# A change to a kernel

A Trainium2 kernel in raw Bass. Each change is traced through the code before it is run; then its result is given, and at the end why.

## The inputs

From the reference program:

~~~python
kernel_name = 'mk_prb_d1_jaxref_r4_5e4d83'
~~~

The reference program's inputs, by name, type and shape:

~~~text
L0_attn_x: float32 [2, 1024, 512]
L0_attn_Wq: float32 [512, 512]
L0_attn_Wk: float32 [512, 512]
L0_attn_Wv: float32 [512, 512]
L0_attn_Wg: float32 [512, 512]
L0_attn_Wo: float32 [512, 512]
L0_attn_gamma: float32 [512]
L0_attn_beta: float32 [512]
L0_ffn_up_kernel: float32 [512, 2048]
L0_ffn_up_bias: float32 [2048]
L0_ffn_down_kernel: float32 [2048, 512]
L0_ffn_down_bias: float32 [512]
~~~

## The kernel

This version passes the check below. Parts that the changes do not touch are left out, as marked.

~~~python
from contextlib import ExitStack
import numpy as np
import concourse.bass as bass
from concourse import mybir
from concourse.alu_op_type import AluOpType as ALU
F32 = mybir.dt.float32
F16 = mybir.dt.float16
BF16 = mybir.dt.bfloat16
I32 = mybir.dt.int32
U16 = mybir.dt.uint16
U8 = mybir.dt.uint8
ACT = mybir.ActivationFunctionType
AX = mybir.AxisListType
P = 128
B, L, D, H = 2, 1024, 512, 16
HD = D // H
F = 4 * D
DT, FT = D // P, F // P
HPT = P // HD
C = 32
TB = 256
TG = B * TB
G = L // TB
NT = TG // P
NCH, CB = TG // C, TB // C
EPS = 1e-5
WS = 1024.0
LEAST = 2.0 ** -28
QB = 32
QW = 1024
EXPONENT = 0x7F800000
MAIN = [("F", 0), ("W", 0), ("F", 1), ("F", 2), ("F", 3), ("A", 0), ("U", 0), ("F", 4), ("A", 1), ("U", 1),
        ("F", 5), ("C", 1), ("X", 0), ("F", 6), ("F", 7), ("A", 2), ("U", 2), ("F", 8), ("F", 9), ("A", 3),
        ("U", 3), ("F", 10), ("S", 0), ("F", 11), ("F", 12), ("F", 13), ("F", 14), ("F", 15), ("F", 16),
        ("Y", 0), ("Y", 1), ("Y", 2), ("Y", 3)]
FFN_ITEMS = ("F", "W")
BANK_TURN = [("Ad", 0), ("Al", 0), ("U", 0), ("Ad", 1), ("Al", 1), ("U", 1), ("Ad", 2), ("Al", 2), ("U", 2),
             ("Ad", 3), ("Al", 3), ("U", 3), ("Y", 0), ("Y", 1), ("Y", 2), ("Y", 3)]
FIRST = 0
DVE_STEPS = 67
def first(g):
    return isinstance(g, int) and g == FIRST
class Tally:
    def __init__(self, sem):
        self.sem, self.base, self.n = sem, 0, 0
    def at(self, base):
        self.base, self.n = base, 0
    def mark(self, instruction):
        self.n += 1
        instruction.then_inc(self.sem, 1)
    def now(self):
        return self.base + self.n
def layer_kernel(nc, x, Wq, Wk, Wv, Wg, Wo, gamma, beta, w_up, b_up, w_dn, b_dn, ident, masks, out):
    with ExitStack() as ctx:
        def sb(name, shape, dt):
            return ctx.enter_context(nc.sbuf_tensor(name, shape, dt))
        def sem(name):
            return ctx.enter_context(nc.semaphore(name))
        wT = sb("wT", [P, 4, 2, DT, D], F16)
        woT = sb("woT", [P, 2, DT, D], F16)
        wup = sb("wup", [P, DT, F], BF16)
        wdn = sb("wdn", [P, FT, D], BF16)
# ... lines 63 to 65 left out
        row = sb("row", [P, D], F32)
        idf = sb("idf", [P, P], F32)
# ... lines 68 to 71 left out
        nat = sb("nat", [P, NT, D], F32)
        hl = sb("hl", [P, NT, 2, D], F16)
# ... lines 74 to 77 left out
        xr = sb("xr", [P, 2, D], F32)
        xnT = sb("xnT", [P, 2, DT, TG], F16)
        xpT = sb("xpT", [P, 2, DT, TG], F16)
        ynT = sb("ynT", [P, 2, DT, TG], F16)
# ... lines 82 to 84 left out
        V = sb("V", [P, DT, TG], F32)
        A = sb("A", [P, DT, NCH, C], F32)
        S = sb("S", [P, DT, B, CB + 1, HD], F32)
        Stmp = sb("Stmp", [P, DT, B, HD], F32)
        suf = sb("suf", [P, 2 * TG], F32)
        Qd = sb("Qd", [P, 2, TG], F32)
# ... lines 91 to 95 left out
        KT = sb("KT", [P, 2, TG], F32)
        hid = sb("hid", [P, 2, TG], F32)
        hh = sb("hh", [P, 2, 2, TG], F16)
        qst = ynT[:, 0, :, :].rearrange("p a b -> p (a b)").bitcast(F32)
        qx = ynT[:, 1, :, :].rearrange("p a b -> p (a b)").bitcast(F32)
        qu = hid[:, :, :].rearrange("p a b -> p (a b)")
        q0 = hh[:, 0, :, :].rearrange("p a b -> p (a b)").bitcast(BF16)
        q1 = hh[:, 1, :, :].rearrange("p a b -> p (a b)").bitcast(BF16)
        q2 = xr[:, 0, :].bitcast(BF16)
        qb = xr[:, 1, :]
        acc = [ctx.enter_context(nc.psum_tensor(f"acc{j}", [P, D], F32)) for j in range(4)]
        two = [ctx.enter_context(nc.psum_tensor(f"two{j}", [P, D], F32)) for j in range(2)]
        gla = [ctx.enter_context(nc.psum_tensor(f"gla{j}", [P, D], F32)) for j in range(2)]
        proj_bank = [two[0], two[1], gla[0], gla[1]]
        x_in = sem("x_in")
        w_in = [sem(f"w_in{m}") for m in range(5)]
        c_in = sem("c_in")
        q_in = sem("q_in")
        res_in = [sem(f"res_in{i}") for i in range(2)]
        out_done = [sem(f"out_done{i}") for i in range(2)]
        xp_copied = sem("xp_copied")
        dve_step = sem("dve_step")
# ... lines 118 to 122 left out
        row_ok = sem("row_ok")
        c_ready = sem("c_ready")
        p_ready = sem("p_ready")
        q_ready = sem("q_ready")
        q_read = sem("q_read")
        ln_stat = sem("ln_stat")
        ln_ve = sem("ln_ve")
        ln_rstd = sem("ln_rstd")
        ln_norm = sem("ln_norm")
        ln_hi = sem("ln_hi")
        ln_lo = sem("ln_lo")
# ... lines 134 to 163 left out
        up_v = w_up.rearrange("(t p) (s n) -> t s p n", p=P, n=QW)
        dn_v = w_dn.rearrange("(s u p) n -> s p u n", p=P, u=QW // D)
        SLICES = [("up", t, s) for t in range(DT) for s in range(F // QW)] + [("dn", 0, s) for s in range(FT * D // QW)]
        def tile_of(dram, g, j):
            return dram[:, j // (NT // B), bass.ds(g, 1), j % (NT // B), :].rearrange("p a d -> p (a d)")
        def ln_index(kind, g):
            if kind == "y":
                return 2 * g + 2
            return 2 * g - 1
        def transposed_index(n):
            return n - 1 if isinstance(n, int) and n == 2 * G else n
        def bank_of(kind, dt):
            return gla[BANK_TURN.index((kind, dt)) % 2]
# ... lines 177 to 183 left out
        def _(sp):
            def load_x(g):
                for b in range(B):
                    sp.dma_start(nat[:, b * 2:b * 2 + 2, :],
                                 x_g[:, b, bass.ds(g, 1), :, :].rearrange("p a j d -> p (a j) d")).then_inc(x_in, 16)
            stages = [pre, k, q, V, A]
            load_x(0)
            sp.dma_start(idf[:], ident).then_inc(c_in, 16)
            sp.dma_start(Q8[:, 0, 0:64], masks).then_inc(c_in, 16)
            sp.dma_start(gam[:], gamma.rearrange("(t p) -> p t", p=P), allow_slow_non_contiguous=True).then_inc(c_in, 16)
            sp.dma_start(bet[:], beta.rearrange("(t p) -> p t", p=P), allow_slow_non_contiguous=True).then_inc(c_in, 16)
            sp.dma_start(bup[:], b_up.rearrange("(t p) -> p t", p=P), allow_slow_non_contiguous=True).then_inc(c_in, 16)
            sp.dma_start(row[:], b_dn.rearrange("(a d) -> a d", a=1).to_broadcast([P, D])).then_inc(c_in, 16)
            for m, w in enumerate((Wg, Wk, Wq, Wv, Wo)):
                dst = stages[m][:] if m < 4 else A[:].rearrange("p a b c -> p a (b c)")
                sp.dma_start(dst, w.rearrange("(t p) n -> p t n", p=P)).then_inc(w_in[m], 16)
            for n, (kind, t, s) in enumerate(SLICES):
                if n:
                    sp.wait_ge(q_read, n)
                src, dst = (up_v[t, s], qst) if kind == "up" else (dn_v[s], qst.rearrange("p (u n) -> p u n", n=D))
                sp.dma_start(dst, src).then_inc(q_in, 16)
                if n == 1:
                    sp.wait_ge(ln_lo, 4)
                    load_x(1)
            sp.wait_ge(hl_out, 4)
            sp.dma_start(xpT[:], xnT[:]).then_inc(xp_copied, 16)
            def outputs(g, more):
                for j in range(NT):
                    sp.wait_ge(comb, 4 * (g - 1) + j + 1)
                    sp.dma_start(tile_of(out_g, g - 1, j), xr[:, j % 2, :]).then_inc(out_done[j % 2], 16)
                    if j < 2:
                        sp.wait_ge(out_done[j], 32 * (g - 1) + 16)
                        sp.dma_start(xr[:, j, :], tile_of(x_g, g - 1, j + 2)).then_inc(res_in[j], 16)
                for j in range(2):
                    sp.wait_ge(out_done[j], 32 * g)
                    if more:
                        sp.dma_start(xr[:, j, :], tile_of(x_g, g, j)).then_inc(res_in[j], 16)
            sp.wait_ge(q_ready, len(SLICES))
            for j in range(2):
                sp.dma_start(xr[:, j, :], tile_of(x_g, 0, j)).then_inc(res_in[j], 16)
            with sp.Fori(1, G) as g:
                sp.wait_ge(ln_lo, 4 * (2 * g + 1))
                load_x((g + 1) % G)
                sp.wait_ge(up_mm, 16 * g)
                sp.dma_start(xpT[:], xnT[:]).then_inc(xp_copied, 16)
                outputs(g, True)
            outputs(G, False)
        @block.gpsimd
        def _(pool):
            nc.gpsimd.memset(eps[:], EPS).then_inc(p_ready, 1)
            nc.gpsimd.memset(half[:], -0.5).then_inc(p_ready, 1)
            def layer_norm(n):
                pool.wait_ge(ln_stat, 4 * n + 4)
                nc.gpsimd.tensor_tensor(ve[:], mv[:, :, 1], eps[:], ALU.add).then_inc(ln_ve, 1)
                pool.wait_ge(ln_ve, n + 1)
                nc.gpsimd.tensor_tensor(rstd[:], ve[:], half[:], ALU.pow).then_inc(ln_rstd, 1)
                for j in range(NT):
                    pool.wait_ge(ln_hi, 4 * n + j + 1)
                    nc.gpsimd.tensor_tensor(hl[:, j, 1, :], nat[:, j, :], hl[:, j, 0, :], ALU.subtract).then_inc(ln_lo, 1)
            def residual(g, j):
                pool.wait_ge(res_in[j % 2], 32 * (g - 1) + 16 * (j // 2) + 16)
                nc.gpsimd.tensor_tensor(xr[:, j % 2, :], xr[:, j % 2, :], row[:], ALU.add).then_inc(res_ok, 1)
            def main(g, ffn, rec):
                if ffn:
                    layer_norm(ln_index("y", g - 1))
                    for j in range(2):
                        residual(g, j)
                for kind, i in MAIN:
                    if kind == "F" and ffn and i < FT:
                        n = FT * (g - 1) + i
                        pool.wait_ge(h_hi, n + 1)
                        if i >= 2:
                            pool.wait_ge(dn_mm, (FT - 1) * (g - 1) + i - 1)
                        nc.gpsimd.tensor_tensor(hh[:, i % 2, 1, :], hid[:, i % 2, :], hh[:, i % 2, 0, :],
                                                ALU.subtract).then_inc(h_lo, 1)
                    if kind == "X" and rec:
                        layer_norm(ln_index("x", g + 1))
                if ffn:
                    for j in range(2, NT):
                        residual(g, j)
            pool.wait_ge(p_ready, 2)
            layer_norm(0)
            pool.wait_ge(row_ok, 1)
            main(FIRST, False, True)
            with pool.Fori(1, G) as g:
                main(g, True, True)
            main(G, True, False)
        @block.scalar
        def _(act):
            def transposed(n, dst, j):
                act.wait_ge(hl_T, 4 * transposed_index(n) + j + 1)
                src = two[j % 2][:].bitcast(F16).rearrange("p (h t c) -> p h t c", h=2, t=DT)
                nc.scalar.activation(dst[:, :, :, j * P:(j + 1) * P], src, ACT.Copy).then_inc(hl_out, 1)
            def main(g, ffn, rec):
                if rec:
                    if not first(g):
                        act.wait_ge(xp_copied, 16 * g)
                    for j in range(NT):
                        transposed(0 if first(g) else ln_index("x", g), xnT, j)
                    if ffn:
                        act.wait_ge(y_T, 4 * g)
                    for dt in range(DT):
                        n = 16 * g + 4 * dt
                        act.wait_ge(proj, n + 1)
                        nc.scalar.activation(pre[:, dt, :], proj_bank[0][:], ACT.Sigmoid, scale=1.0 / WS).then_inc(proj_out, 1)
                        act.wait_ge(proj, n + 2)
                        nc.scalar.activation(k[:, dt, :], proj_bank[1][:], ACT.Copy, scale=1.0 / WS).then_inc(proj_out, 1)
                        act.wait_ge(proj, n + 3)
                        nc.scalar.activation(q[:, dt, :], proj_bank[2][:], ACT.Copy,
                                             scale=HD ** -0.5 / WS / WS).then_inc(proj_out, 1)
                if ffn:
                    for j in range(NT):
                        transposed(ln_index("y", g - 1), ynT, j)
                for kind, i in MAIN:
                    if kind == "F" and ffn and i < FT:
                        n = FT * (g - 1) + i
                        act.wait_ge(up_mm, n + 1)
                        if i >= 2:
                            act.wait_ge(h_lo, n - 1)
                        nc.scalar.activation(hid[:, i % 2, :], two[i % 2][:], ACT.Gelu_apprx_tanh,
                                             bias=bup[:, i:i + 1]).then_inc(h_f, 1)
                        act.wait_ge(h_f, n + 1)
                        if i >= 2:
                            act.wait_ge(dn_mm, (FT - 1) * (g - 1) + i - 1)
                        nc.scalar.activation(hh[:, i % 2, 0, :], hid[:, i % 2, :], ACT.Copy).then_inc(h_hi, 1)
                    if kind == "U" and rec:
                        act.wait_ge(u_mm, 4 * g + i + 1)
                        if ffn and i == 0:
                            act.wait_ge(carry, g)
                        nc.scalar.activation(S[:, i, :, 1:, :],
                                             bank_of("U", i)[:].rearrange("p (b c v) -> p b c v", b=B, c=CB),
                                             ACT.Copy).then_inc(u_out, 1)
                    if kind == "Y" and rec:
                        act.wait_ge(y_mm, 4 * g + i + 1)
                        nc.scalar.activation(pre[:, i, :], bank_of("Y", i)[:], ACT.Copy).then_inc(y_out, 1)
            act.wait_ge(c_ready, 1)
            for m in range(5):
                for t in range(DT):
                    n = DT * m + t
                    act.wait_ge(w_T, n + 1)
                    bank = proj_bank[n % 4]
                    if m == 4:
                        if t >= 2:
                            act.wait_ge(row_mm, t - 1)
                        nc.scalar.activation(Kd[:, :, :].rearrange("p a b -> p (a b)")[:, (t % 2) * D:(t % 2 + 1) * D],
                                             bank[:], ACT.Copy).then_inc(wo_copy, 1)
                        nc.scalar.activation(woT[:, 0, t, :], bank[:], ACT.Identity,
                                             scale=gam[:, t:t + 1]).then_inc(w_hi, 1)
                    else:
                        nc.scalar.activation(wT[:, m, 0, t, :], bank[:], ACT.Copy, scale=WS).then_inc(w_hi, 1)
            main(FIRST, False, True)
            with act.Fori(1, G) as g:
                main(g, True, True)
            main(G, True, False)
        @block.vector
        def _(dve):
            chain = Tally(dve_step)
            def link(instruction):
                chain.mark(instruction)
                dve.wait_ge(dve_step, chain.now())
# ... lines 344 to 357 left out
            def v_transposed(g, dt):
                dve.wait_ge(proj, 16 * g + 4 * dt + 4)
                nc.vector.transpose(V[:, dt, :], proj_bank[3][:]).then_inc(v_out, 1)
            def of(t, hf):
                return t[:, 2 * hf:2 * hf + 2, :].rearrange("p a b -> p (a b)")
# ... lines 363 to 371 left out
            def decays(g, hf):
                dve.wait_ge(proj_out, 12 * g + 6 * hf + 6)
                a = of(pre, hf)
                link(nc.vector.tensor_scalar(a, a, LEAST, None, ALU.max))
                pairs, s2 = blocks(a, 2), blocks(suf[:], 2)
                chain.mark(nc.vector.memset(s2[:, :, 1:2], 1.0))
                link(nc.vector.tensor_copy(s2[:, :, 0:1], pairs[:, :, 1:2]))
                link(nc.vector.tensor_tensor(pairs[:, :, 1:2], pairs[:, :, 1:2], pairs[:, :, 0:1], ALU.mult))
                double(hf, 2)
            def in_block(g, hf):
                if hf:
                    dve.wait_ge(a_d, 4 * g + 2)
                p, s = blocks(of(pre, hf), 8), blocks(suf[:], 8)
                qv, kv = blocks(of(q, hf), 8), blocks(of(k, hf), 8)
                qd, kd = (blocks(t[:].rearrange("p a b -> p (a b)"), 8) for t in (Qd, Kd))
                chain.mark(nc.vector.reciprocal(qd[:, :, 0:4], s[:, :, 0:4]))
                chain.mark(nc.vector.reciprocal(kd[:, :, 4:8], p[:, :, 4:8]))
                chain.mark(nc.vector.tensor_tensor(qd[:, :, 4:8], qv[:, :, 4:8], p[:, :, 4:8], ALU.mult))
                link(nc.vector.tensor_tensor(kd[:, :, 0:4], kv[:, :, 0:4], s[:, :, 0:4], ALU.mult))
                chain.mark(nc.vector.tensor_tensor(qd[:, :, 0:4], qd[:, :, 0:4], qv[:, :, 0:4], ALU.mult))
                nc.vector.tensor_tensor(kd[:, :, 4:8], kd[:, :, 4:8], kv[:, :, 4:8], ALU.mult).then_inc(qk_d, 1)
# ... lines 393 to 409 left out
            def rest_of_chain(g, hf):
                double(hf, 4)
                level(g, hf, 8, Q8, K8)
                double(hf, 8)
                level(g, hf, 16, Q16, K16)
                double(hf, 16)
                whole_chunk(g, hf)
# ... lines 417 to 442 left out
            def combine(g, j):
                dve.wait_ge(acc_ok, 4 * (g - 1) + j + 1)
                dve.wait_ge(res_ok, 4 * (g - 1) + j + 1)
                nc.vector.scalar_tensor_tensor(xr[:, j % 2, :], acc[j][:], 1.0 / WS, xr[:, j % 2, :],
                                               ALU.mult, ALU.add).then_inc(comb, 1)
            def quantise(n):
                kind, t, s = SLICES[n]
                dve.wait_ge(q_in, 16 * (n + 1))
                nb = QW // QB
                blk = qx.rearrange("p (n b) -> p n b", b=QB)
                amax, inv, scl = qb[:, 0:nb], qb[:, nb:2 * nb], qb[:, 2 * nb:3 * nb]
                nc.vector.transpose(qx, qst).then_inc(q_read, 1)
                dve.wait_ge(q_read, n + 1)
                link(nc.vector.tensor_reduce(amax, blk, AX.X, ALU.max, apply_absolute_value=True))
                link(nc.vector.tensor_scalar(amax, amax, 1e-30, None, ALU.max))
                e = amax.bitcast(I32)
                link(nc.vector.tensor_scalar(e, e, EXPONENT, None, ALU.bitwise_and))
                chain.mark(nc.vector.tensor_scalar(inv.bitcast(I32), e, -1.0, float(257 << 23), ALU.mult, ALU.add))
                up = 0 if kind == "up" else 10
                link(nc.vector.tensor_scalar(scl.bitcast(I32), e, float((up - 3) << 23), None, ALU.add))
                link(nc.vector.tensor_tensor(blk, blk, inv.unsqueeze(2).to_broadcast([P, nb, QB]), ALU.mult))
                link(nc.vector.tensor_scalar(qu.bitcast(I32), qx.bitcast(I32), 0x7FFFFFFF, None, ALU.bitwise_and))
                chain.mark(nc.vector.tensor_scalar(q0, qu, 0.5, None, ALU.is_ge))
                link(nc.vector.tensor_scalar(q1, qu, 1.5, None, ALU.is_ge))
                link(nc.vector.tensor_scalar(qu, qu, 2.0, 12.0, ALU.max, ALU.min))
                chain.mark(nc.vector.tensor_tensor(q0, q0, q1, ALU.add))
                high = qu.bitcast(U16).rearrange("p (n two) -> p n two", two=2)[:, :, 1]
                r = q2.bitcast(U16)
                link(nc.vector.tensor_scalar(r, high, 32.0, None, ALU.add))
                link(nc.vector.tensor_scalar(r, r, 0xFFC0, None, ALU.bitwise_and))
                link(nc.vector.tensor_tensor(q0, q0, q2, ALU.add))
                link(nc.vector.scalar_tensor_tensor(q0.rearrange("p (n b) -> p n b", b=QB),
                                                    q0.rearrange("p (n b) -> p n b", b=QB), -2.0,
                                                    scl.unsqueeze(2).to_broadcast([P, nb, QB]), ALU.add, ALU.mult))
                sign = qx.bitcast(U16).rearrange("p (n two) -> p n two", two=2)[:, :, 1]
                link(nc.vector.scalar_tensor_tensor(q0.bitcast(U16), sign, 0x8000, q0.bitcast(U16),
                                                    ALU.bitwise_and, ALU.bitwise_or))
                dst = (wup[:, t, s * QW:(s + 1) * QW] if kind == "up" else
                       wdn[:, s * (QW // D):(s + 1) * (QW // D), :].rearrange("p a b -> p (a b)"))
                nc.vector.transpose(dst, q0).then_inc(q_ready, 1)
                dve.wait_ge(q_ready, n + 1)
            def main(g, ffn, rec, slices=()):
                slices = list(slices)
                def some(n):
                    for _ in range(n):
                        if slices:
                            quantise(slices.pop(0))
                y_src = lambda j: acc[j][:]
                if ffn:
                    n = ln_index("y", g - 1)
                    statistics(n, y_src, y_T, lambda j: 4 * (g - 1) + j + 1)
                    dve.wait_ge(hl_T, 4 * transposed_index(n))
                    normalise(n, y_src)
                if rec:
                    if ffn:
                        nc.vector.tensor_copy(S[:, :, :, 0, :], S[:, :, :, CB, :]).then_inc(carry, 1)
                    v_transposed(g, 0)
                    v_transposed(g, 1)
                    decays(g, 0)
                    v_transposed(g, 2)
                    in_block(g, 0)
                    v_transposed(g, 3)
                    rest_of_chain(g, 0)
                for kind, i in MAIN:
                    if not rec and kind not in FFN_ITEMS:
                        continue
                    if kind == "C":
                        decays(g, 1)
                        in_block(g, 1)
                        rest_of_chain(g, 1)
                        some(1)
                    if kind == "X":
                        n = ln_index("x", g + 1)
                        statistics(n, lambda j: nat[:, j, :], x_in, lambda j: 32 * (g + 2))
                        dve.wait_ge(hl_T, 4 * transposed_index(n))
                        normalise(n, lambda j: nat[:, j, :])
                    if kind == "A":
                        some(1)
                        weights_out(g, i)
                    if kind == "S":
                        some(2)
                        states(g)
                    if kind == "F" and i == FT and ffn:
                        for j in range(NT):
                            combine(g, j)
                some(len(slices))
            dve.wait_ge(c_in, 96)
            chain.mark(nc.vector.tensor_copy(idh[:], idf[:]))
            chain.mark(nc.vector.tensor_copy(msk[:], Q8[:, 0, 0:64]))
            chain.mark(nc.vector.memset(K8[:], 0.0))
            chain.mark(nc.vector.memset(K16[:], 0.0))
# ... lines 534 to 540 left out
            for m in range(5):
                for t in range(DT):
                    dve.wait_ge(w_hi, DT * m + t + 1)
                    bank = proj_bank[(DT * m + t) % 4]
                    dst, hi, s = ((woT[:, 1, t, :], woT[:, 0, t, :], gam[:, t:t + 1]) if m == 4 else
                                  (wT[:, m, 1, t, :], wT[:, m, 0, t, :], WS))
                    nc.vector.scalar_tensor_tensor(dst, bank[:], s, hi, ALU.mult, ALU.subtract).then_inc(w_lo, 1)
            dve.wait_ge(row_mm, DT)
            nc.vector.tensor_tensor(row[:], row[:], acc[0][:], ALU.add).then_inc(row_ok, 1)
            dve.wait_ge(w_T, 5 * DT)
            link(nc.vector.memset(A[:], 0.0))
            main(FIRST, False, True, range(len(SLICES)))
            before = chain.now()
            with dve.Fori(1, G) as g:
                chain.at(before + (g - 1) * DVE_STEPS)
# ... lines 556 to 560 left out
        def _(pe):
# ... lines 562 to 613 left out
            def tiles(dst, lhsT, rhs, start=True, stop=True):
                for i in range(HPT):
                    r = slice(HD * i, HD * (i + 1))
                    last = nc.tensor.matmul(dst[r], lhsT[r], rhs[r], start=start, stop=stop)
                return last
# ... lines 619 to 637 left out
                    last = tiles(bank_of("U", dt)[:, r], KT[:, dt % 2, r], V[:, dt, r])
                last.then_inc(u_mm, 1)
            def outputs(g, dt):
                wait_apart(pe, *turn(g, "Y", dt), (a_l_out, 4 * g + dt + 1), (s_ok, g + 1))
                for c in range(NCH):
                    r = slice(C * c, C * (c + 1))
                    tiles(bank_of("Y", dt)[:, r], V[:, dt, r], A[:, dt, c, :], True, False)
                    last = tiles(bank_of("Y", dt)[:, r], S[:, dt, c // CB, c % CB, :], q[:, dt, r], False, True)
                last.then_inc(y_mm, 1)
            def main(g, ffn, rec):
                if rec:
                    for j in range(NT):
                        halves_T(0 if first(g) else ln_index("x", g), j)
                if ffn:
                    for j in range(NT):
                        pe.wait_ge(y_out, 4 * g)
                        for t in range(DT):
                            last = nc.tensor.transpose(acc[j][:, t * P:(t + 1) * P], pre[:, t, j * P:(j + 1) * P], idf[:])
                        last.then_inc(y_T, 1)
                if rec:
                    pe.wait_ge(hl_out, (4 if first(g) else 4 * ln_index("x", g) + 4))
                    for dt in range(DT):
                        project(g, dt)
                    pe.wait_ge(proj_out, 12 * g + 12)
                    pe.wait_ge(v_out, 4 * g + 4)
                if ffn:
                    n = ln_index("y", g - 1)
                    for j in range(NT):
                        halves_T(n, j)
                for kind, i in MAIN:
                    if kind == "F" and ffn:
                        if i == 0:
                            pe.wait_ge(hl_out, 4 * transposed_index(ln_index("y", g - 1)) + 4)
                            pe.wait_ge(xp_copied, 16 * g)
                            pe.wait_ge(q_ready, len(SLICES))
                        if i < FT:
                            up(g, i)
                        if i:
                            down(g, i - 1)
                    if kind == "W" and ffn:
                        output_projection(g)
                    if kind == "A" and rec:
                        weights(g, i)
                    if kind == "U" and rec:
                        chunk_states(g, i)
                    if kind == "Y" and rec:
                        outputs(g, i)
                if ffn and rec:
                    pe.wait_ge(comb, 4 * g)
            pe.wait_ge(c_in, 96)
            for m in range(5):
                pe.wait_ge(w_in[m], 16)
                stage = (pre, k, q, V, A)[m]
                for t in range(DT):
# ... lines 692 to 695 left out
                    for o in range(DT):
                        src = stage[:, o, t * P:(t + 1) * P] if m < 4 else stage[:, o, :, :].rearrange("p a b -> p (a b)")[:, t * P:(t + 1) * P]
                        last = nc.tensor.transpose(bank[:, o * P:(o + 1) * P], src, idf[:])
                    last.then_inc(w_T, 1)
                    if m == 4:
                        pe.wait_ge(wo_copy, t + 1)
                        mm = nc.tensor.matmul(acc[0][:], Qd[:].rearrange("p a b -> p (a b)")[:, t * P:(t + 1) * P],
                                              Kd[:].rearrange("p a b -> p (a b)")[:, (t % 2) * D:(t % 2 + 1) * D],
                                              start=(t == 0), stop=(t == DT - 1))
                        mm.then_inc(row_mm, 1)
            pe.wait_ge(w_lo, 5 * DT)
            main(FIRST, False, True)
            with pe.Fori(1, G) as g:
                main(g, True, True)
            main(G, True, False)
_INS = ["L0_attn_x", "L0_attn_Wq", "L0_attn_Wk", "L0_attn_Wv", "L0_attn_Wg", "L0_attn_Wo", "L0_attn_gamma",
# ... lines 712 to 719 left out
    return np.eye(P, dtype=np.float32), np.concatenate([in_block, level8, level16], axis=1).astype(np.float32)
def kernel(**inputs):
# ... lines 722 to 729 left out
    for name, a in named:
        arrays[f"in_{name}_dram"] = a
        args.append(nc.dram_tensor(f"in_{name}_dram", a.shape, _mybir.dt.from_np(a.dtype), kind="ExternalInput").ap())
    out = nc.dram_tensor("out_0_dram", (B, L, D), _mybir.dt.float32, kind="ExternalOutput").ap()
# ... lines 734 to 737 left out
~~~

## The check

Each version is built for the chip and then run in the instruction-level simulator with its race detector on. The run must end, and the outputs must be finite and agree with the reference within bounds. A version can fail by a data race, a semaphore race, a deadlock, NaN or inf, wrong values, a read of memory that it has not written, or a refusal by the build. The simulator fills memory that was never written with NaN and refuses most reads of bytes that still belong to an earlier tile.

## Change 1, to the kernel above

~~~diff
--- before.py
+++ after.py
@@ -29,13 +29,15 @@
 QB = 32
 QW = 1024
 EXPONENT = 0x7F800000
+LEAST_EXPONENT = float(int(np.float32(1e-30).view(np.int32)) & EXPONENT)
 MAIN = [("F", 0), ("W", 0), ("F", 1), ("F", 2), ("F", 3), ("A", 0), ("U", 0), ("F", 4), ("A", 1), ("U", 1),
-        ("F", 5), ("C", 1), ("X", 0), ("F", 6), ("F", 7), ("A", 2), ("U", 2), ("F", 8), ("F", 9), ("A", 3),
-        ("U", 3), ("F", 10), ("S", 0), ("F", 11), ("F", 12), ("F", 13), ("F", 14), ("F", 15), ("F", 16),
+        ("F", 5), ("C", 1), ("F", 6), ("F", 7), ("A", 2), ("U", 2), ("F", 8), ("F", 9), ("A", 3),
+        ("U", 3), ("X", 0), ("F", 10), ("S", 0), ("F", 11), ("X", 1), ("F", 12), ("F", 13), ("F", 14), ("F", 15), ("F", 16),
         ("Y", 0), ("Y", 1), ("Y", 2), ("Y", 3)]
 FFN_ITEMS = ("F", "W")
 BANK_TURN = [("Ad", 0), ("Al", 0), ("U", 0), ("Ad", 1), ("Al", 1), ("U", 1), ("Ad", 2), ("Al", 2), ("U", 2),
              ("Ad", 3), ("Al", 3), ("U", 3), ("Y", 0), ("Y", 1), ("Y", 2), ("Y", 3)]
+QUANTISE_AT = {("A", 0): 1, ("A", 1): 1, ("C", 1): 2, ("A", 2): 1, ("A", 3): 1, ("S", 0): 3}
 FIRST = 0
 DVE_STEPS = 67
 def first(g):
@@ -50,6 +52,13 @@
         instruction.then_inc(self.sem, 1)
     def now(self):
         return self.base + self.n
+class Steps:
+    def __init__(self):
+        self.next = 0
+    def run(self, step, n):
+        for _ in range(n):
+            step(self.next)
+            self.next += 1
 def layer_kernel(nc, x, Wq, Wk, Wv, Wg, Wo, gamma, beta, w_up, b_up, w_dn, b_dn, ident, masks, out):
     with ExitStack() as ctx:
         def sb(name, shape, dt):
@@ -96,21 +105,23 @@
         KT = sb("KT", [P, 2, TG], F32)
         hid = sb("hid", [P, 2, TG], F32)
         hh = sb("hh", [P, 2, 2, TG], F16)
-        qst = ynT[:, 0, :, :].rearrange("p a b -> p (a b)").bitcast(F32)
-        qx = ynT[:, 1, :, :].rearrange("p a b -> p (a b)").bitcast(F32)
-        qu = hid[:, :, :].rearrange("p a b -> p (a b)")
-        q0 = hh[:, 0, :, :].rearrange("p a b -> p (a b)").bitcast(BF16)
-        q1 = hh[:, 1, :, :].rearrange("p a b -> p (a b)").bitcast(BF16)
-        q2 = xr[:, 0, :].bitcast(BF16)
-        qb = xr[:, 1, :]
+        qst = ynT[:].rearrange("p h a b -> p h (a b)").bitcast(F32)
+        qy = hid[:].rearrange("p a b -> p (a b)")
+        qm = hh[:].rearrange("p f h b -> p f (h b)").bitcast(BF16)
+        qsign = xr[:].bitcast(BF16)
+        qabs = xpT[:, 0, 0:2, :].rearrange("p a b -> p (a b)").bitcast(BF16)
+        qsmall = xpT[:, 0, 2:4, :].rearrange("p a b -> p (a b)").bitcast(BF16)
+        qblk = sb("qblk", [P, 4, QW // QB], F32)
+        idb = sb("idb", [P, P], BF16)
         acc = [ctx.enter_context(nc.psum_tensor(f"acc{j}", [P, D], F32)) for j in range(4)]
         two = [ctx.enter_context(nc.psum_tensor(f"two{j}", [P, D], F32)) for j in range(2)]
         gla = [ctx.enter_context(nc.psum_tensor(f"gla{j}", [P, D], F32)) for j in range(2)]
         proj_bank = [two[0], two[1], gla[0], gla[1]]
+        back = acc[3][:].bitcast(BF16)
         x_in = sem("x_in")
         w_in = [sem(f"w_in{m}") for m in range(5)]
         c_in = sem("c_in")
-        q_in = sem("q_in")
+        q_in = [sem(f"q_in{i}") for i in range(2)]
         res_in = [sem(f"res_in{i}") for i in range(2)]
         out_done = [sem(f"out_done{i}") for i in range(2)]
         xp_copied = sem("xp_copied")
@@ -123,8 +134,15 @@
         row_ok = sem("row_ok")
         c_ready = sem("c_ready")
         p_ready = sem("p_ready")
+        q_T = sem("q_T")
+        q_y = sem("q_y")
+        q_abs = sem("q_abs")
+        q_sign = sem("q_sign")
+        q_m = sem("q_m")
+        q_small = sem("q_small")
+        q_code = sem("q_code")
+        q_TT = sem("q_TT")
         q_ready = sem("q_ready")
-        q_read = sem("q_read")
         ln_stat = sem("ln_stat")
         ln_ve = sem("ln_ve")
         ln_rstd = sem("ln_rstd")
@@ -194,18 +212,23 @@
             sp.dma_start(bet[:], beta.rearrange("(t p) -> p t", p=P), allow_slow_non_contiguous=True).then_inc(c_in, 16)
             sp.dma_start(bup[:], b_up.rearrange("(t p) -> p t", p=P), allow_slow_non_contiguous=True).then_inc(c_in, 16)
             sp.dma_start(row[:], b_dn.rearrange("(a d) -> a d", a=1).to_broadcast([P, D])).then_inc(c_in, 16)
+            def load_slice(n):
+                kind, t, s = SLICES[n]
+                src = up_v[t, s] if kind == "up" else dn_v[s]
+                dst = qst[:, n % 2, :] if kind == "up" else qst[:, n % 2, :].rearrange("p (u n) -> p u n", n=D)
+                sp.dma_start(dst, src).then_inc(q_in[n % 2], 16)
             for m, w in enumerate((Wg, Wk, Wq, Wv, Wo)):
                 dst = stages[m][:] if m < 4 else A[:].rearrange("p a b c -> p a (b c)")
                 sp.dma_start(dst, w.rearrange("(t p) n -> p t n", p=P)).then_inc(w_in[m], 16)
-            for n, (kind, t, s) in enumerate(SLICES):
-                if n:
-                    sp.wait_ge(q_read, n)
-                src, dst = (up_v[t, s], qst) if kind == "up" else (dn_v[s], qst.rearrange("p (u n) -> p u n", n=D))
-                sp.dma_start(dst, src).then_inc(q_in, 16)
-                if n == 1:
-                    sp.wait_ge(ln_lo, 4)
-                    load_x(1)
+                if m in (1, 2):
+                    load_slice(m - 1)
+            sp.wait_ge(ln_lo, 4)
+            load_x(1)
+            for n in range(2, len(SLICES)):
+                sp.wait_ge(q_T, n - 1)
+                load_slice(n)
             sp.wait_ge(hl_out, 4)
+            sp.wait_ge(q_ready, len(SLICES))
             sp.dma_start(xpT[:], xnT[:]).then_inc(xp_copied, 16)
             def outputs(g, more):
                 for j in range(NT):
@@ -218,7 +241,6 @@
                     sp.wait_ge(out_done[j], 32 * g)
                     if more:
                         sp.dma_start(xr[:, j, :], tile_of(x_g, g, j)).then_inc(res_in[j], 16)
-            sp.wait_ge(q_ready, len(SLICES))
             for j in range(2):
                 sp.dma_start(xr[:, j, :], tile_of(x_g, 0, j)).then_inc(res_in[j], 16)
             with sp.Fori(1, G) as g:
@@ -232,22 +254,39 @@
         def _(pool):
             nc.gpsimd.memset(eps[:], EPS).then_inc(p_ready, 1)
             nc.gpsimd.memset(half[:], -0.5).then_inc(p_ready, 1)
-            def layer_norm(n):
+            def low_halves(n):
+                for j in range(NT):
+                    pool.wait_ge(ln_hi, 4 * n + j + 1)
+                    nc.gpsimd.tensor_tensor(hl[:, j, 1, :], nat[:, j, :], hl[:, j, 0, :], ALU.subtract).then_inc(ln_lo, 1)
+            def layer_norm(n, low=True):
                 pool.wait_ge(ln_stat, 4 * n + 4)
                 nc.gpsimd.tensor_tensor(ve[:], mv[:, :, 1], eps[:], ALU.add).then_inc(ln_ve, 1)
                 pool.wait_ge(ln_ve, n + 1)
                 nc.gpsimd.tensor_tensor(rstd[:], ve[:], half[:], ALU.pow).then_inc(ln_rstd, 1)
-                for j in range(NT):
-                    pool.wait_ge(ln_hi, 4 * n + j + 1)
-                    nc.gpsimd.tensor_tensor(hl[:, j, 1, :], nat[:, j, :], hl[:, j, 0, :], ALU.subtract).then_inc(ln_lo, 1)
+                if low:
+                    low_halves(n)
             def residual(g, j):
                 pool.wait_ge(res_in[j % 2], 32 * (g - 1) + 16 * (j // 2) + 16)
                 nc.gpsimd.tensor_tensor(xr[:, j % 2, :], xr[:, j % 2, :], row[:], ALU.add).then_inc(res_ok, 1)
+            def quantise(i):
+                if i >= len(SLICES):
+                    return
+                pool.wait_ge(q_abs, i + 1)
+                pool.wait_ge(q_m, i + 1)
+                if i:
+                    pool.wait_ge(q_code, i)
+                nc.gpsimd.tensor_scalar(qsmall, qabs, 0.5, None, ALU.is_ge).then_inc(q_small, 1)
+                nc.gpsimd.tensor_scalar(qabs, qabs, 1.5, -2.0, ALU.is_ge, ALU.add).then_inc(q_small, 1)
+                pool.wait_ge(q_small, 3 * i + 2)
+                nc.gpsimd.tensor_tensor(qsmall, qsmall, qabs, ALU.add).then_inc(q_small, 1)
             def main(g, ffn, rec):
                 if ffn:
                     layer_norm(ln_index("y", g - 1))
                     for j in range(2):
                         residual(g, j)
+                if first(g):
+                    for _ in range(DT):
+                        steps.run(quantise, 1)
                 for kind, i in MAIN:
                     if kind == "F" and ffn and i < FT:
                         n = FT * (g - 1) + i
@@ -256,13 +295,20 @@
                             pool.wait_ge(dn_mm, (FT - 1) * (g - 1) + i - 1)
                         nc.gpsimd.tensor_tensor(hh[:, i % 2, 1, :], hid[:, i % 2, :], hh[:, i % 2, 0, :],
                                                 ALU.subtract).then_inc(h_lo, 1)
-                    if kind == "X" and rec:
-                        layer_norm(ln_index("x", g + 1))
+                    if kind == "X" and i == 0 and rec:
+                        layer_norm(ln_index("x", g + 1), low=False)
+                    if kind == "X" and i == 1 and rec:
+                        low_halves(ln_index("x", g + 1))
+                    if first(g):
+                        steps.run(quantise, QUANTISE_AT.get((kind, i), 0))
                 if ffn:
                     for j in range(2, NT):
                         residual(g, j)
+            steps = Steps()
             pool.wait_ge(p_ready, 2)
             layer_norm(0)
+            for m in range(5):
+                steps.run(quantise, 1)
             pool.wait_ge(row_ok, 1)
             main(FIRST, False, True)
             with pool.Fori(1, G) as g:
@@ -274,6 +320,22 @@
                 act.wait_ge(hl_T, 4 * transposed_index(n) + j + 1)
                 src = two[j % 2][:].bitcast(F16).rearrange("p (h t c) -> p h t c", h=2, t=DT)
                 nc.scalar.activation(dst[:, :, :, j * P:(j + 1) * P], src, ACT.Copy).then_inc(hl_out, 1)
+            def quantise(i):
+                if i < len(SLICES):
+                    cut = qy.bitcast(BF16).rearrange("p (n two) -> p n two", two=2)[:, :, 1]
+                    act.wait_ge(q_y, i + 1)
+                    if i:
+                        act.wait_ge(q_small, 3 * i)
+                    nc.scalar.activation(qabs, cut, ACT.Abs).then_inc(q_abs, 1)
+                    if i >= 2:
+                        act.wait_ge(q_code, i - 1)
+                    nc.scalar.activation(qsign[:, i % 2, :], cut, ACT.Sign).then_inc(q_sign, 1)
+                if i >= 2:
+                    kind, t, s = SLICES[i - 2]
+                    dst = (wup[:, t, s * QW:(s + 1) * QW] if kind == "up" else
+                           wdn[:, s * (QW // D):(s + 1) * (QW // D), :].rearrange("p a b -> p (a b)"))
+                    act.wait_ge(q_TT, i - 1)
+                    nc.scalar.activation(dst, back, ACT.Copy).then_inc(q_ready, 1)
             def main(g, ffn, rec):
                 if rec:
                     if not first(g):
@@ -291,6 +353,8 @@
                         act.wait_ge(proj, n + 3)
                         nc.scalar.activation(q[:, dt, :], proj_bank[2][:], ACT.Copy,
                                              scale=HD ** -0.5 / WS / WS).then_inc(proj_out, 1)
+                        if first(g):
+                            steps.run(quantise, 1)
                 if ffn:
                     for j in range(NT):
                         transposed(ln_index("y", g - 1), ynT, j)
@@ -316,6 +380,9 @@
                     if kind == "Y" and rec:
                         act.wait_ge(y_mm, 4 * g + i + 1)
                         nc.scalar.activation(pre[:, i, :], bank_of("Y", i)[:], ACT.Copy).then_inc(y_out, 1)
+                    if first(g):
+                        steps.run(quantise, QUANTISE_AT.get((kind, i), 0))
+            steps = Steps()
             act.wait_ge(c_ready, 1)
             for m in range(5):
                 for t in range(DT):
@@ -331,6 +398,7 @@
                                              scale=gam[:, t:t + 1]).then_inc(w_hi, 1)
                     else:
                         nc.scalar.activation(wT[:, m, 0, t, :], bank[:], ACT.Copy, scale=WS).then_inc(w_hi, 1)
+                steps.run(quantise, 1)
             main(FIRST, False, True)
             with act.Fori(1, G) as g:
                 main(g, True, True)
@@ -445,48 +513,51 @@
                 dve.wait_ge(res_ok, 4 * (g - 1) + j + 1)
                 nc.vector.scalar_tensor_tensor(xr[:, j % 2, :], acc[j][:], 1.0 / WS, xr[:, j % 2, :],
                                                ALU.mult, ALU.add).then_inc(comb, 1)
-            def quantise(n):
-                kind, t, s = SLICES[n]
-                dve.wait_ge(q_in, 16 * (n + 1))
+            def quantise(i):
                 nb = QW // QB
-                blk = qx.rearrange("p (n b) -> p n b", b=QB)
-                amax, inv, scl = qb[:, 0:nb], qb[:, nb:2 * nb], qb[:, 2 * nb:3 * nb]
-                nc.vector.transpose(qx, qst).then_inc(q_read, 1)
-                dve.wait_ge(q_read, n + 1)
-                link(nc.vector.tensor_reduce(amax, blk, AX.X, ALU.max, apply_absolute_value=True))
-                link(nc.vector.tensor_scalar(amax, amax, 1e-30, None, ALU.max))
-                e = amax.bitcast(I32)
-                link(nc.vector.tensor_scalar(e, e, EXPONENT, None, ALU.bitwise_and))
-                chain.mark(nc.vector.tensor_scalar(inv.bitcast(I32), e, -1.0, float(257 << 23), ALU.mult, ALU.add))
-                up = 0 if kind == "up" else 10
-                link(nc.vector.tensor_scalar(scl.bitcast(I32), e, float((up - 3) << 23), None, ALU.add))
-                link(nc.vector.tensor_tensor(blk, blk, inv.unsqueeze(2).to_broadcast([P, nb, QB]), ALU.mult))
-                link(nc.vector.tensor_scalar(qu.bitcast(I32), qx.bitcast(I32), 0x7FFFFFFF, None, ALU.bitwise_and))
-                chain.mark(nc.vector.tensor_scalar(q0, qu, 0.5, None, ALU.is_ge))
-                link(nc.vector.tensor_scalar(q1, qu, 1.5, None, ALU.is_ge))
-                link(nc.vector.tensor_scalar(qu, qu, 2.0, 12.0, ALU.max, ALU.min))
-                chain.mark(nc.vector.tensor_tensor(q0, q0, q1, ALU.add))
-                high = qu.bitcast(U16).rearrange("p (n two) -> p n two", two=2)[:, :, 1]
-                r = q2.bitcast(U16)
-                link(nc.vector.tensor_scalar(r, high, 32.0, None, ALU.add))
-                link(nc.vector.tensor_scalar(r, r, 0xFFC0, None, ALU.bitwise_and))
-                link(nc.vector.tensor_tensor(q0, q0, q2, ALU.add))
-                link(nc.vector.scalar_tensor_tensor(q0.rearrange("p (n b) -> p n b", b=QB),
-                                                    q0.rearrange("p (n b) -> p n b", b=QB), -2.0,
-                                                    scl.unsqueeze(2).to_broadcast([P, nb, QB]), ALU.add, ALU.mult))
-                sign = qx.bitcast(U16).rearrange("p (n two) -> p n two", two=2)[:, :, 1]
-                link(nc.vector.scalar_tensor_tensor(q0.bitcast(U16), sign, 0x8000, q0.bitcast(U16),
-                                                    ALU.bitwise_and, ALU.bitwise_or))
-                dst = (wup[:, t, s * QW:(s + 1) * QW] if kind == "up" else
-                       wdn[:, s * (QW // D):(s + 1) * (QW // D), :].rearrange("p a b -> p (a b)"))
-                nc.vector.transpose(dst, q0).then_inc(q_ready, 1)
-                dve.wait_ge(q_ready, n + 1)
-            def main(g, ffn, rec, slices=()):
-                slices = list(slices)
-                def some(n):
-                    for _ in range(n):
-                        if slices:
-                            quantise(slices.pop(0))
+                def blk(ap):
+                    return ap.rearrange("p (n b) -> p n b", b=QB)
+                if i < len(SLICES):
+                    kind, t, s = SLICES[i]
+                    amax, inv, scl = qblk[:, 0, :], qblk[:, 1, :], qblk[:, 2 + i % 2, :]
+                    dve.wait_ge(q_T, i + 1)
+                    up = 0 if kind == "up" else 10
+                    for h in range(2):
+                        r = slice(h * nb // 2, (h + 1) * nb // 2)
+                        chain.mark(nc.vector.tensor_reduce(amax[:, r], blk(acc[h][:]), AX.X, ALU.max,
+                                                           apply_absolute_value=True))
+                    dve.wait_ge(dve_step, chain.now())
+                    e = amax.bitcast(I32)
+                    link(nc.vector.tensor_scalar(e, e, EXPONENT, None, ALU.bitwise_and))
+                    link(nc.vector.tensor_scalar(scl.bitcast(I32), e, LEAST_EXPONENT, float((up - 3) << 23), ALU.max, ALU.add))
+                    link(nc.vector.tensor_scalar(inv.bitcast(I32), scl.bitcast(I32), -1.0, float((254 + up) << 23), ALU.mult, ALU.add))
+                    if i:
+                        dve.wait_ge(q_sign, i)
+                    for h in range(2):
+                        r = slice(h * nb // 2, (h + 1) * nb // 2)
+                        y = nc.vector.tensor_tensor(blk(qy[:, h * D:(h + 1) * D]), blk(acc[h][:]),
+                                                    inv[:, r].unsqueeze(2).to_broadcast([P, nb // 2, QB]), ALU.mult)
+                        if h:
+                            y.then_inc(q_y, 1)
+                if 1 <= i <= len(SLICES):
+                    n = i - 1
+                    m = qm[:, n % 2, :]
+                    scl = qblk[:, 2 + n % 2, :].bitcast(BF16).rearrange("p (n two) -> p n two", two=2)[:, :, 1:2]
+                    dve.wait_ge(q_small, 3 * n + 3)
+                    link(nc.vector.tensor_tensor(m, m, qsmall, ALU.add))
+                    link(nc.vector.tensor_tensor(blk(m), blk(m), scl.to_broadcast([P, nb, QB]), ALU.mult))
+                    nc.vector.tensor_tensor(m, m, qsign[:, n % 2, :], ALU.mult).then_inc(q_code, 1)
+                if i < len(SLICES):
+                    m = qm[:, i % 2, :]
+                    dve.wait_ge(q_abs, i + 1)
+                    if i >= 2:
+                        dve.wait_ge(q_TT, i - 1)
+                    link(nc.vector.tensor_scalar(m, qabs, 2.0, 12.0, ALU.max, ALU.min))
+                    bits = m.bitcast(U16)
+                    link(nc.vector.tensor_scalar(bits, bits, 32.0, None, ALU.add))
+                    nc.vector.tensor_scalar(bits, bits, 0xFFC0, None, ALU.bitwise_and).then_inc(q_m, 1)
+                    dve.wait_ge(q_m, i + 1)
+            def main(g, ffn, rec):
                 y_src = lambda j: acc[j][:]
                 if ffn:
                     n = ln_index("y", g - 1)
@@ -496,12 +567,17 @@
                 if rec:
                     if ffn:
                         nc.vector.tensor_copy(S[:, :, :, 0, :], S[:, :, :, CB, :]).then_inc(carry, 1)
+                    more = 1 if first(g) else 0
                     v_transposed(g, 0)
+                    steps.run(quantise, more)
                     v_transposed(g, 1)
+                    steps.run(quantise, more)
                     decays(g, 0)
                     v_transposed(g, 2)
+                    steps.run(quantise, more)
                     in_block(g, 0)
                     v_transposed(g, 3)
+                    steps.run(quantise, more)
                     rest_of_chain(g, 0)
                 for kind, i in MAIN:
                     if not rec and kind not in FFN_ITEMS:
@@ -510,23 +586,23 @@
                         decays(g, 1)
                         in_block(g, 1)
                         rest_of_chain(g, 1)
-                        some(1)
-                    if kind == "X":
+                    if kind == "X" and i == 0:
                         n = ln_index("x", g + 1)
                         statistics(n, lambda j: nat[:, j, :], x_in, lambda j: 32 * (g + 2))
                         dve.wait_ge(hl_T, 4 * transposed_index(n))
                         normalise(n, lambda j: nat[:, j, :])
                     if kind == "A":
-                        some(1)
                         weights_out(g, i)
                     if kind == "S":
-                        some(2)
                         states(g)
                     if kind == "F" and i == FT and ffn:
                         for j in range(NT):
                             combine(g, j)
-                some(len(slices))
+                    if first(g):
+                        steps.run(quantise, QUANTISE_AT.get((kind, i), 0))
+            steps = Steps()
             dve.wait_ge(c_in, 96)
+            chain.mark(nc.vector.tensor_copy(idb[:], idf[:]))
             chain.mark(nc.vector.tensor_copy(idh[:], idf[:]))
             chain.mark(nc.vector.tensor_copy(msk[:], Q8[:, 0, 0:64]))
             chain.mark(nc.vector.memset(K8[:], 0.0))
@@ -545,11 +621,12 @@
                     dst, hi, s = ((woT[:, 1, t, :], woT[:, 0, t, :], gam[:, t:t + 1]) if m == 4 else
                                   (wT[:, m, 1, t, :], wT[:, m, 0, t, :], WS))
                     nc.vector.scalar_tensor_tensor(dst, bank[:], s, hi, ALU.mult, ALU.subtract).then_inc(w_lo, 1)
+                steps.run(quantise, 1)
             dve.wait_ge(row_mm, DT)
-            nc.vector.tensor_tensor(row[:], row[:], acc[0][:], ALU.add).then_inc(row_ok, 1)
+            nc.vector.tensor_tensor(row[:], row[:], acc[2][:], ALU.add).then_inc(row_ok, 1)
             dve.wait_ge(w_T, 5 * DT)
             link(nc.vector.memset(A[:], 0.0))
-            main(FIRST, False, True, range(len(SLICES)))
+            main(FIRST, False, True)
             before = chain.now()
             with dve.Fori(1, G) as g:
                 chain.at(before + (g - 1) * DVE_STEPS)
@@ -644,6 +721,22 @@
                     tiles(bank_of("Y", dt)[:, r], V[:, dt, r], A[:, dt, c, :], True, False)
                     last = tiles(bank_of("Y", dt)[:, r], S[:, dt, c // CB, c % CB, :], q[:, dt, r], False, True)
                 last.then_inc(y_mm, 1)
+            def quantise(i):
+                if i < len(SLICES):
+                    pe.wait_ge(q_in[i % 2], 16 * (i // 2 + 1))
+                    if i:
+                        pe.wait_ge(q_y, i)
+                    for b in range(QW // P):
+                        last = nc.tensor.transpose(acc[b // 4][:, (b % 4) * P:(b % 4 + 1) * P],
+                                                   qst[:, i % 2, b * P:(b + 1) * P], idf[:])
+                    last.then_inc(q_T, 1)
+                if i >= 2:
+                    pe.wait_ge(q_code, i - 1)
+                    if i >= 3:
+                        pe.wait_ge(q_ready, i - 2)
+                    for b in range(QW // P):
+                        last = nc.tensor.transpose(back[:, b * P:(b + 1) * P], qm[:, i % 2, b * P:(b + 1) * P], idb[:])
+                    last.then_inc(q_TT, 1)
             def main(g, ffn, rec):
                 if rec:
                     for j in range(NT):
@@ -658,6 +751,8 @@
                     pe.wait_ge(hl_out, (4 if first(g) else 4 * ln_index("x", g) + 4))
                     for dt in range(DT):
                         project(g, dt)
+                        if first(g):
+                            steps.run(quantise, 1)
                     pe.wait_ge(proj_out, 12 * g + 12)
                     pe.wait_ge(v_out, 4 * g + 4)
                 if ffn:
@@ -682,8 +777,11 @@
                         chunk_states(g, i)
                     if kind == "Y" and rec:
                         outputs(g, i)
+                    if first(g):
+                        steps.run(quantise, QUANTISE_AT.get((kind, i), 0))
                 if ffn and rec:
                     pe.wait_ge(comb, 4 * g)
+            steps = Steps()
             pe.wait_ge(c_in, 96)
             for m in range(5):
                 pe.wait_ge(w_in[m], 16)
@@ -699,10 +797,11 @@
                     last.then_inc(w_T, 1)
                     if m == 4:
                         pe.wait_ge(wo_copy, t + 1)
-                        mm = nc.tensor.matmul(acc[0][:], Qd[:].rearrange("p a b -> p (a b)")[:, t * P:(t + 1) * P],
+                        mm = nc.tensor.matmul(acc[2][:], Qd[:].rearrange("p a b -> p (a b)")[:, t * P:(t + 1) * P],
                                               Kd[:].rearrange("p a b -> p (a b)")[:, (t % 2) * D:(t % 2 + 1) * D],
                                               start=(t == 0), stop=(t == DT - 1))
                         mm.then_inc(row_mm, 1)
+                steps.run(quantise, 1)
             pe.wait_ge(w_lo, 5 * DT)
             main(FIRST, False, True)
             with pe.Fori(1, G) as g:
~~~

### Trace

1. Hunks in diff order.
- Constants: `LEAST_EXPONENT`; `MAIN` moves `("X",0)` after `("U",3)` and adds `("X",1)`; `QUANTISE_AT`; class `Steps`.
- Buffers: `qst` is two slots in `ynT`; `qy` in `hid`; `qm` two slots in `hh`; `qsign` two slots in `xr`; `qabs`, `qsmall` in `xpT`; new `qblk` (512 B) and `idb` (256 B); `back` is `acc[3]` as BF16.
- Semaphores: `q_in` split in two; `q_T, q_y, q_abs, q_sign, q_m, q_small, q_code, q_TT` added; `q_read` removed.
- SP: slices 0 and 1 load between weights; the rest wait on `q_T`; `q_ready` moves before the `xpT` copy.
- Pool: `low_halves` split off; `quantise`.
- ACT: Abs, Sign and the copy into `wup`/`wdn`.
- DVE: new `quantise`, `idb`, row sum from `acc[2]`.
- PE: transposes in and back, row matmul to `acc[2]`.

2. Trip counts. `SLICES` has 4*2 = 8 up and 16*512/1024 = 8 down, 16 in all. Each engine runs 5 steps in the m loop, 4 in the projection phase, then 1+1+2+1+1+3 = 9: steps 0..17. ACT and PE finish slice i-2, so step 17 finishes slice 15. DVE codes slice i-1, so step 16 codes slice 15. Pool returns at 16 and 17. Final counts: `q_ready` 16, `q_code` 16, `q_small` 48. SP's wait for 16 is met.

3. Shapes. `ynT` half is 4*512 F16 = 1024 F32, one slot. `hh[:, f]` is 2*512 two-byte values = 1024 BF16. `xr[:, j]` is 512 F32 = 1024 BF16. `xpT[:, 0, 0:2]` is 1024. `acc[3]` is 2 KiB = 1024 BF16, one bank. All indices fit.

4. Does the loading race? Slice n goes to slot n%2 after `sp.wait_ge(q_T, n - 1)`, meaning slice n-2 was transposed. n=2 needs 1, n=15 needs 14. PE waits `q_in[i % 2]` at 16*(i//2+1); at i=15 this is 128, eight loads. The next load on a semaphore is issued only after PE met the earlier count, so partial counts of two DMAs in flight cannot mix, the hazard the Trainium skill's DMA page describes.

5. PSUM. PE step i writes `acc[0]`, `acc[1]` after `pe.wait_ge(q_y, i)`; `q_y` follows the h=1 multiply, and h=0 precedes it on the strictly FIFO DVE queue. DVE reads after `q_T` i+1. `back` for slice i-2 waits `q_ready` i-2, so ACT has read slice i-3; i=3 waits 1, i=17 waits 15. Row matmuls accumulate in `acc[2]`, a bank no quantise step touches, so their `start` bit clearing is isolated.

6. Is a 2-byte transpose into PSUM legal? Output and input are both BF16, unit step, 128 even elements from a 4-byte boundary. The Trainium skill's PSUM page says each element then lands at its own address. ACT may read BF16 from PSUM.

7. SBUF reuse at i=0, 2, 15.
- `qy`: DVE step i waits `q_sign` i, after ACT's Abs and Sign reads of slice i-1.
- `qabs`: ACT waits `q_small` 3i. Pool's overwrite of slice i-1 came after `q_m` i, hence after DVE's clamp read it. At i=15 this is 45.
- `qsmall`: Pool waits `q_code` i, after DVE added slice i-1.
- `qsign[i%2]`: ACT waits `q_code` i-1, slice i-2 consumed.
- `qm[i%2]`: DVE waits `q_TT` i-1, slice i-2 transposed back.
- `scl` alternates slots; its reads are linked.

8. Pool's first compare reads `qabs`, and its second overwrites it with no wait between. Is this a race? On the chip, both cover the same partitions, and each Q7 core finishes its share of one instruction before its share of the next. The cross-core hazard needs partitions of another core, which this elementwise work never reads. The third instruction waits 3i+2 for its inputs.

9. Can a step deadlock? PE step i first half needs DVE i-1. DVE i first half needs PE i and ACT i-1. ACT i needs DVE i's `q_y` and Pool i-1. PE i second half needs DVE i-1 `q_code` and ACT i-1 `q_ready`. DVE i last part needs ACT i's `q_abs` and PE i's `q_TT`. ACT's copy needs `q_TT`. Pool i needs DVE i. No edge returns. PE step 17 needs only `q_code` 16 and `q_ready` 15.

10. Interleaving in the setup: all three of PE, ACT, DVE put step m after weight m. The `wo_copy`/`row_mm` exchange at m=4 comes after step 3 everywhere. Pool runs steps 0..4 after `layer_norm(0)`, before waiting on `row_ok`, which DVE issues after step 4. In the first main, PE runs project dt then step 5+dt, ACT its three copies then the step, DVE `v_transposed` then the step. `decays(0, 0)` needs `proj_out` 6, from dt 0 and 1, preceding ACT step 6. Nothing needs a later project before its step.

11. MAIN: DVE step 11 follows its `C` chain; PE and ACT reach step 11 after `U1`. PE step 11 needs DVE step 10. PE step 12 needs the chain's end, whose printed PE waits (`a_d` 2) are already met. Parts of the chain (`level`, `double`, `whole_chunk`) are left out. At `S`, DVE states and ACT's U copies precede step 15 in the same order; PE step 16 waits for DVE step 15. Bodies of `weights`, `weights_out`, `chunk_states` and `states` are left out.

12. Moved `X`. Pool passes step 14, then needs `ln_stat` 8; DVE gives it after its step 14. In a loop trip, Pool at `X0` has done F9; PE needs `h_lo` of F10 only at `F11`, after `A3` and `U3`. DVE reaches `X0` once PE's `A3` is done. No cycle. DVE normalises after `X0`; Pool subtracts at `X1`. `nat` is next loaded after a later `ln_lo`, and in the loop the next y normalise waits `hl_T`, which needs those low halves. Counts are unchanged. `DVE_STEPS` stays 67: the removed links were first-pass only.

13. Exit hazards. `xpT` copy waits `q_ready` 16, which follows `q_TT`, `q_code` and all scratch reads. `xr` loads come later on SP. `idb` is written before any `q_code`, which PE awaits before using it. At g=1 PE writes `acc[3]` after `y_out` 4; ACT's last `back` read precedes its Y copies in its FIFO. `hid` and `hh` are first rewritten behind PE's `q_ready` wait. Growth is 768 B; the total cannot be formed, with lines 63 to 65 and others left out.

14. Values. 1e-30 has biased exponent 27, so `LEAST_EXPONENT` is 27<<23, exact in fp32. Exponents are multiples of 2^23, so max/add are exact. inv = (254+up)-(E+up-3) = 257-E, as before. A full PE transpose puts rows on the free axis, so groups of 32 are the same 32 rows of a column; transposing each 128 block back restores the layout, down slices too. Truncating y to BF16 before 0.5, 1.5 and the 2..12 clamp changes no comparison, all bounds being BF16 values; old rounding also used the high half. The -2 moves into the second compare. Sums, a power-of-two `scl` high half and a sign are exact; Sign(0)=0 multiplies a zero code.

15. Operand legality: `tensor_scalar` compare and add on Pool touch SBUF only; DVE's multiply has one PSUM input; bit ops stay on DVE, and 0x4140+32 is exact. Whether the builder takes Pool's `is_ge` in BF16, the Trainium skill does not say; it shows no ban.

16. No fault follows from the printed lines. The riskiest access is the refill of `qm[i % 2]` while slice i-2 is transposed back, closed by `dve.wait_ge(q_TT, i - 1)`; the next is ACT's overwrite of `qabs`, closed by `act.wait_ge(q_small, 3 * i)`. What remains is aliasing in unseen lines and builder limits. The forecast is a pass.

Verdict before the run: it passes the check (chance of passing: 80 in 100).

### Result

The version failed with a data race.

~~~text
RaceCondition: Single-core race (core 0)
READ(xr) without proper synchronization with prior op WRITE(xr) which is Activation instruction #89, but this READ is only synchronized with Activation instructions through #88.
Prior Instruction I-794 : ACT Activation wait:S[q_code]>=14 out=[dt.bfloat16@xr_set+1024:[[2048, 128], [1, 1024]]] in=[dt.bfloat16@hid_set+1:[[2048, 128], [2, 1024]], 0, 1, 0] func=ActivationFunctionType.Sign  update:S[q_sign]++1
Current Instruction I-1911 : DVE TensorTensor wait:S[dve_step]>=219 out=[dt.bfloat16@hh_set+1024:[[2048, 128], [1, 1024]]] in=[dt.bfloat16@hh_set+1024:[[2048, 128], [1, 1024]], dt.bfloat16@xr_set+1024:[[2048, 128], [1, 1024]]] op=AluOpType.mult  update:S[q_code]++1
~~~

## Trying a fix

The DVE multiply into `m` reads half 1 of `xr`, `qsign[:, 1, :]`, without being ordered after ACT's Sign, instruction #89; the read is covered only through #88. The Sign waits for `q_code` >= 14, so it is step 15 and slice 15; `dve_step` >= 219 is the reader's wait. DVE multiplies slice n in step n + 1. For slices 0 to 14 that step first passes `dve.wait_ge(q_sign, i)`, which also covers this read. Step 16 skips it, because it stands under `if i < len(SLICES)`. `q_small` 48 proves only the preceding Abs, through `q_abs` 16. The change's new `quantise` on DVE set this off. The multiply needs `q_sign` n + 1 for every slice, so the wait belongs in the coding branch. The other waits of that branch and of PE's and ACT's last steps stand in their own branches.

~~~diff
--- before.py
+++ after.py
@@ -545,4 +545,5 @@
                     scl = qblk[:, 2 + n % 2, :].bitcast(BF16).rearrange("p (n two) -> p n two", two=2)[:, :, 1:2]
                     dve.wait_ge(q_small, 3 * n + 3)
+                    dve.wait_ge(q_sign, n + 1)
                     link(nc.vector.tensor_tensor(m, m, qsmall, ALU.add))
                     link(nc.vector.tensor_tensor(blk(m), blk(m), scl.to_broadcast([P, nb, QB]), ALU.mult))
~~~

For slice 15 the new wait asks for `q_sign` 16, which ACT's step 15 raises after needing only `q_code` 14, so no cycle forms. For earlier slices the count is already met. No buffer, step count or semaphore is added. The reported race is in the last slice, so the earlier uses of the scratch have mostly been run. What remains is the first pass's tail, the moved `X` work in the loop and the values. Chance of passing: 82 in 100.

The patched version passed the check.

The run confirms that the wait closes the reported race and that nothing else fails the check; the patched version was not run on a chip. It cures the fault and gives up only the last coding step's overlap of the Sign with the two `link` operations before the reading multiply. The forecast's "needing only `q_code` 14" is false: that ACT step also waits for `q_y` 16 and `q_small` 45.

## Why change 1 failed

The deciding rule is from the code and message: the read needs a wait on the Sign's own increment, or on one that is ordered after the Sign. The Trainium skill's overview calls unsynchronised access to the same memory by two engines a real hazard. Before the change DVE took the sign itself from `qx`, in its `link` chain. On the chip nothing would order the read after the Sign either; whether the read would come too early there was not measured.

The trace in hindsight. Step 7 went wrong. It closed `qsign[i%2]` with "ACT waits `q_code` i-1, slice i-2 consumed". That orders only ACT's overwrite after DVE's read. Nobody asked what orders DVE's read after ACT's write. The same step cited `q_sign` i only as protection for `qy`, missing that it also carried the read of `qsign`.

Step 2 had already written "step 16 codes slice 15". Setting that beside the `if i < len(SLICES):` guard would have shown the wait absent on exactly that trip. Step 16 then ranked the refill of `qm` as riskiest and forecast a pass; its "No fault follows from the printed lines" is false, since the fault stands in printed lines.

To carry over. When a software pipeline splits a step into guarded blocks, run the drain trip by hand and list, for each operand the later block reads, which wait orders its producer. A wait in a block skipped on that trip protects nothing beyond what its earlier runs covered, and a wait on an earlier instruction of the same producer does not cover the next one.
